# A change to a kernel

A Trainium2 kernel in Tile. Each change is traced through the code before it is run; then its result is given, and at the end why.

## The inputs

From the reference program:

~~~python
kernel_name = 'mk_adj_preln_d2_adj_512_3d8471'
def setup_inputs(seed: int = 0):
    np.random.seed(seed)
    _w = jnp.asarray
    def _rec_inputs():
        import jax
        import jax.numpy as jnp
        _gk = jax.random.key(seed)
        x = -0.0003929 + 0.9999 * jax.random.normal(jax.random.fold_in(_gk, 1), (64, 256, 512), jnp.float32)
        _a = jax.random.bernoulli(jax.random.fold_in(_gk, 2), 0.0625, (256, 256))
        _a = jnp.logical_or(_a, jnp.swapaxes(_a, -1, -2))
        _a = jnp.logical_or(_a, jnp.eye(256, dtype=bool))
        _af = _a.astype(jnp.float32)
        _af = _af * jax.random.uniform(jax.random.fold_in(_gk, 3), (256, 256), jnp.float32, 0.05, 1)
        adj = _af
        return x, adj
    x, adj = _rec_inputs()
    def _L0_gnn_setup():
        import jax, jax.numpy as jnp
        import numpy as np
        B, N, D, O = (8, 4096, 512, 512)
        key = jax.random.key(seed)
        k1, k2, k3, k4 = jax.random.split(key, 4)
        x = jax.random.normal(k1, (B, N, D), dtype=jnp.float32)
        adj = jax.random.uniform(k2, (N, N), dtype=jnp.float32)
        weight = jax.random.normal(k3, (D, O), dtype=jnp.float32) * 0.02
        bias = jax.random.normal(k4, (O,), dtype=jnp.float32) * 0.02
        return {'x': x, 'adj': adj, 'weight': weight, 'bias': bias}
    _L0_gnn_all = _L0_gnn_setup()
    _L0_gnn_in = {k: v for k, v in _L0_gnn_all.items() if k in ('weight', 'bias', )}
    del _L0_gnn_all
    def _L1_gnn_setup():
        import jax, jax.numpy as jnp
        import numpy as np
        B, N, D, H = (4, 2048, 512, 8)
        HD = D // H
        key = jax.random.key(seed)
        ks = jax.random.split(key, 10)
        x = jax.random.normal(ks[0], (B, N, D), dtype=jnp.float32)
        adj = (jax.random.uniform(ks[1], (N, N)) < 0.1).astype(jnp.float32)
        s = 1.0 / np.sqrt(D)
        Wq = jax.random.normal(ks[2], (D, D), dtype=jnp.float32) * s
        Wk = jax.random.normal(ks[3], (D, D), dtype=jnp.float32) * s
        Wv = jax.random.normal(ks[4], (D, D), dtype=jnp.float32) * s
        Wo = jax.random.normal(ks[5], (D, D), dtype=jnp.float32) * s
        bq = jnp.zeros((D,), jnp.float32)
        bk = jnp.zeros((D,), jnp.float32)
        bv = jnp.zeros((D,), jnp.float32)
        bo = jnp.zeros((D,), jnp.float32)
        return {'x': x, 'adj': adj, 'Wq': Wq, 'bq': bq, 'Wk': Wk, 'bk': bk, 'Wv': Wv, 'bv': bv, 'Wo': Wo, 'bo': bo}
    _L1_gnn_all = _L1_gnn_setup()
    _L1_gnn_in = {k: v for k, v in _L1_gnn_all.items() if k in ('Wq', 'bq', 'Wk', 'bk', 'Wv', 'bv', 'Wo', 'bo', )}
    del _L1_gnn_all
    return {
        "x": x,
        "adj": adj,
        "L0_gnn_weight": _L0_gnn_in["weight"],
        "L0_gnn_bias": _L0_gnn_in["bias"],
        "L1_gnn_Wq": _L1_gnn_in["Wq"],
        "L1_gnn_bq": _L1_gnn_in["bq"],
        "L1_gnn_Wk": _L1_gnn_in["Wk"],
        "L1_gnn_bk": _L1_gnn_in["bk"],
        "L1_gnn_Wv": _L1_gnn_in["Wv"],
        "L1_gnn_bv": _L1_gnn_in["bv"],
        "L1_gnn_Wo": _L1_gnn_in["Wo"],
        "L1_gnn_bo": _L1_gnn_in["bo"],
    }
~~~

## The kernel

This version passes the check below.

~~~python
from contextlib import ExitStack
import concourse.bass as bass
import concourse.tile as tile
from concourse import mybir
from concourse.masks import make_identity
from concourse._compat import with_exitstack
F32 = mybir.dt.float32
I32 = mybir.dt.int32
AF = mybir.ActivationFunctionType
ALU = mybir.AluOpType
AX = mybir.AxisListType
P = 128
EPS = 1e-5
SCALE = 1.0 / 8.0
MASKED = -1000000000.0
BOUND = 1.0e22
def load_weight(nc, pool, w, name):
    t = pool.tile([P, w.shape[0] // P, w.shape[1]], F32, name=name)
    nc.scalar.dma_start(t, w.rearrange("(c p) o -> p c o", p=P))
    return t
def load_row(nc, pool, b, name):
    t = pool.tile([P, b.shape[0]], F32, name=name)
    nc.scalar.dma_start(t, bass.AP(tensor=b.tensor, offset=b.offset, ap=[[0, P], [1, b.shape[0]]]))
    return t
def load_column(nc, pool, b, name):
    t = pool.tile([P, b.shape[0] // P], F32, name=name)
    nc.scalar.dma_start(t, b.rearrange("(c p) -> p c", p=P))
    return t
def moments(nc, pool, mv, t, src, name):
    st = pool.tile([P, nc.vector.BN_STATS_DIM], F32, tag="st", name=f"st_{name}_{t}")
    nc.vector.bn_stats(st, src)
    nc.vector.bn_aggr(mv[:, t, :], st)
def norm_scales(nc, pool, mhalf, mv, name):
    n = mv.shape[1]
    rs = pool.tile([P, n], F32, tag="rs", name=f"rs_{name}")
    nb = pool.tile([P, n], F32, tag="nb", name=f"nb_{name}")
    nc.vector.tensor_scalar(rs, mv[:, :, 1], EPS, None, op0=ALU.add)
    nc.gpsimd.tensor_tensor(rs, rs, mhalf[:, :n], op=ALU.pow)
    nc.vector.scalar_tensor_tensor(nb, mv[:, :, 0], -1.0, rs, op0=ALU.mult, op1=ALU.mult)
    return rs, nb
def general_path(tc, x, adj, w0, b0, wq, bq, wk, bk, wv, bv, wo, bo, out):
    nc = tc.nc
    B, N, D = x.shape
    H, HD = 8, D // 8
    DC, NT, HP = D // P, N // P, H // 2
    with ExitStack() as ctx:
        const = ctx.enter_context(tc.tile_pool(name="g_const", bufs=1))
        act = ctx.enter_context(tc.tile_pool(name="g_act", bufs=1))
        att = ctx.enter_context(tc.tile_pool(name="g_att", bufs=2))
        small = ctx.enter_context(tc.tile_pool(name="g_small", bufs=2))
        psum = ctx.enter_context(tc.tile_pool(name="g_psum", bufs=1, space=bass.MemoryType.PSUM))
        adj_sb = const.tile([P, NT, N], F32, name="g_adj")
        nc.scalar.dma_start(adj_sb, adj.rearrange("(t p) m -> p t m", p=P))
        w0_sb = load_weight(nc, const, w0, "g_w0")
        wq_sb = load_weight(nc, const, wq, "g_wq")
        wk_sb = load_weight(nc, const, wk, "g_wk")
        wv_sb = load_weight(nc, const, wv, "g_wv")
        wo_sb = load_weight(nc, const, wo, "g_wo")
        b0_r = load_row(nc, const, b0, "g_b0")
        bv_r = load_row(nc, const, bv, "g_bv")
        bo_r = load_row(nc, const, bo, "g_bo")
        bq_c = load_column(nc, const, bq, "g_bq")
        bk_c = load_column(nc, const, bk, "g_bk")
        ident = const.tile([P, P], F32, name="g_ident")
        make_identity(nc, ident)
        mhalf = const.tile([P, NT], F32, name="g_mhalf")
        nc.vector.memset(mhalf, -0.5)
        adjT = const.tile([P, NT, N], F32, name="g_adjT")
        pa = psum.tile([P, NT, N], F32, tag="mm", name="g_pa", bufs=2)
        for k in range(NT):
            for t in range(NT):
                nc.tensor.transpose(pa[:, k, t * P:(t + 1) * P], adj_sb[:, t, k * P:(k + 1) * P], ident)
        nc.vector.tensor_copy(adjT, pa)
        mask = const.tile([P, NT, N], F32, name="g_mask")
        nc.vector.tensor_scalar(mask, adj_sb, -1.0, 1.0, op0=ALU.mult, op1=ALU.add)
        nc.vector.tensor_scalar(mask, mask, MASKED, None, op0=ALU.mult)
        mask_b = mask.rearrange("p t m -> p (t m)")[:, None, :].to_broadcast([P, 2, NT * N])
        def body(i):
            xt = act.tile([P, NT, D], F32, name="g_xt")
            nc.sync.dma_start(xt, x[bass.ds(i, 1)].rearrange("b (t p) d -> p (b t) d", p=P))
            mv = small.tile([P, NT, 2], F32, name="g_mv0")
            for t in range(NT):
                moments(nc, small, mv, t, xt[:, t, :], "g0")
            rs, nb = norm_scales(nc, small, mhalf, mv, "g0")
            h = act.tile([P, NT, D], F32, name="g_h")
            for t in range(NT):
                nc.scalar.activation(h[:, t, :], xt[:, t, :], AF.Relu, bias=nb[:, t:t + 1], scale=rs[:, t:t + 1])
            nc.gpsimd.tensor_tensor(xt, xt, b0_r[:, None, :].to_broadcast([P, NT, D]), op=ALU.add)
            yT = act.tile([P, DC, N], F32, name="g_yT")
            for d in range(DC):
                ps = psum.tile([P, N], F32, tag="mm", name=f"g_py{d}", bufs=2)
                for k in range(NT):
                    nc.tensor.matmul(ps, h[:, k, d * P:(d + 1) * P], adjT[:, k, :],
                                     start=(k == 0), stop=(k == NT - 1))
                nc.scalar.copy(yT[:, d, :], ps)
            x1 = act.tile([P, NT, D], F32, name="g_x1")
            mv = small.tile([P, NT, 2], F32, name="g_mv1")
            for t in range(NT):
                ps = psum.tile([P, D], F32, tag="mm", name=f"g_pw{t}", bufs=2)
                for d in range(DC):
                    nc.tensor.matmul(ps, yT[:, d, t * P:(t + 1) * P], w0_sb[:, d, :],
                                     start=(d == 0), stop=(d == DC - 1))
                nc.vector.tensor_tensor(x1[:, t, :], ps, xt[:, t, :], op=ALU.add)
                moments(nc, small, mv, t, x1[:, t, :], "g1")
            rs, nb = norm_scales(nc, small, mhalf, mv, "g1")
            h1T = act.tile([P, DC, N], F32, name="g_h1T")
            for t in range(NT):
                h1 = act.tile([P, D], F32, name="g_h1")
                nc.scalar.activation(h1, x1[:, t, :], AF.Relu, bias=nb[:, t:t + 1], scale=rs[:, t:t + 1])
                ps = psum.tile([P, DC, P], F32, tag="mm", name=f"g_ph{t}", bufs=2)
                for d in range(DC):
                    nc.tensor.transpose(ps[:, d, :], h1[:, d * P:(d + 1) * P], ident)
                nc.vector.tensor_copy(h1T[:, :, t * P:(t + 1) * P], ps)
            nc.gpsimd.tensor_tensor(x1, x1, bo_r[:, None, :].to_broadcast([P, NT, D]), op=ALU.add)
            qk = []
            for w, bias, n in ((wq_sb, bq_c, "q"), (wk_sb, bk_c, "k")):
                o = act.tile([P, HP, N], F32, name=f"g_{n}T")
                for m in range(HP):
                    ps = psum.tile([P, N], F32, tag="mm", name=f"g_p{n}{m}", bufs=2)
                    for d in range(DC):
                        nc.tensor.matmul(ps, w[:, d, m * P:(m + 1) * P], h1T[:, d, :],
                                         start=(d == 0), stop=(d == DC - 1))
                    nc.scalar.activation(o[:, m, :], ps, AF.Identity, bias=bias[:, m:m + 1])
                qk.append(o)
            v = act.tile([P, NT, D], F32, name="g_v")
            for t in range(NT):
                ps = psum.tile([P, D], F32, tag="mm", name=f"g_pv{t}", bufs=2)
                for d in range(DC):
                    nc.tensor.matmul(ps, h1T[:, d, t * P:(t + 1) * P], wv_sb[:, d, :],
                                     start=(d == 0), stop=(d == DC - 1))
                nc.vector.tensor_tensor(v[:, t, :], ps, bv_r, op=ALU.add)
            oT = act.tile([P, HP, N], F32, name="g_oT")
            for hp in range(HP):
                ps = psum.tile([P, 2, NT * N], F32, tag="sc", name=f"g_sc{hp}")
                for t in range(NT):
                    for j in range(2):
                        nc.tensor.matmul(ps[:, j, t * N:(t + 1) * N],
                                         qk[0][j * HD:(j + 1) * HD, hp, t * P:(t + 1) * P],
                                         qk[1][j * HD:(j + 1) * HD, hp, :], start=True, stop=True)
                a = att.tile([P, 2 * NT, N], F32, tag="a", name=f"g_a{hp}")
                nc.vector.scalar_tensor_tensor(a.rearrange("p (j t) m -> p j (t m)", j=2), ps, SCALE, mask_b,
                                               op0=ALU.mult, op1=ALU.add)
                nmax = small.tile([P, 2 * NT], F32, name="g_nmax")
                nc.vector.tensor_reduce(nmax, a, AX.X, ALU.max, negate=True)
                den = small.tile([P, 2 * NT], F32, name="g_den")
                for i4 in range(2 * NT):
                    nc.scalar.activation(a[:, i4, :], a[:, i4, :], AF.Exp, bias=nmax[:, i4:i4 + 1],
                                         accum_out=den[:, i4:i4 + 1])
                rden = small.tile([P, 2 * NT], F32, name="g_rden")
                nc.vector.reciprocal(rden, den)
                for i4 in range(2 * NT):
                    nc.gpsimd.tensor_scalar(a[:, i4, :], a[:, i4, :], rden[:, i4:i4 + 1], None, op0=ALU.mult)
                po = psum.tile([P, N], F32, tag="po", name=f"g_po{hp}")
                aT = att.tile([P, 2, NT, N], F32, tag="aT", name=f"g_aT{hp}")
                for j in range(2):
                    ps = psum.tile([P, NT, N], F32, tag="mm", name=f"g_tr{hp}{j}", bufs=2)
                    for k in range(NT):
                        for t in range(NT):
                            nc.tensor.transpose(ps[:, k, t * P:(t + 1) * P],
                                                a[:, j * NT + t, k * P:(k + 1) * P], ident)
                    nc.scalar.copy(aT[:, j], ps)
                    for k in range(NT):
                        nc.tensor.matmul(po[j * HD:(j + 1) * HD, :], v[:, k, (2 * hp + j) * HD:(2 * hp + j + 1) * HD],
                                         aT[:, j, k, :], start=(k == 0), stop=(k == NT - 1))
                nc.vector.tensor_copy(oT[:, hp, :], po)
            for t in range(NT):
                ps = psum.tile([P, D], F32, tag="mm", name=f"g_pp{t}", bufs=2)
                for c in range(HP):
                    nc.tensor.matmul(ps, oT[:, c, t * P:(t + 1) * P], wo_sb[:, c, :],
                                     start=(c == 0), stop=(c == HP - 1))
                nc.vector.tensor_tensor(x1[:, t, :], ps, x1[:, t, :], op=ALU.add)
            nc.sync.dma_start(out[bass.ds(i, 1)].rearrange("b (t p) d -> p (b t) d", p=P), x1)
        with tc.For_i(0, B, 1) as i:
            body(i)
@with_exitstack
def kernel_body(
    ctx: ExitStack,
    tc: tile.TileContext,
    x: bass.AP,
    adj: bass.AP,
    w0: bass.AP,
    b0: bass.AP,
    wq: bass.AP,
    bq: bass.AP,
    wk: bass.AP,
    bk: bass.AP,
    wv: bass.AP,
    bv: bass.AP,
    wo: bass.AP,
    bo: bass.AP,
    out: bass.AP,
):
    nc = tc.nc
    B, N, D = x.shape
    H, HD = 8, D // 8
    DC = D // P
    NT = N // P
    GB = 2
    T = GB * NT
    GN = GB * N
    NG = B // GB
    HP = H // 2
    assert (N, D, HD, GN) == (256, 512, 64, 512)
    keep = ctx.enter_context(tc.tile_pool(name="keep", bufs=1))
    stats = keep.tile([P, 2, NG * HP], F32, name="stats")
    flag = keep.tile([1, 1], I32, name="flag")
    main = ExitStack()
    const = main.enter_context(tc.tile_pool(name="const", bufs=1))
    xpool = main.enter_context(tc.tile_pool(name="x", bufs=2))
    act = main.enter_context(tc.tile_pool(name="act", bufs=1))
    qkv = main.enter_context(tc.tile_pool(name="qkv", bufs=2))
    att = main.enter_context(tc.tile_pool(name="att", bufs=4))
    small = main.enter_context(tc.tile_pool(name="small", bufs=4))
    psum = main.enter_context(tc.tile_pool(name="psum", bufs=8, space=bass.MemoryType.PSUM))
    main.enter_context(tc.manual_schedule())
    XT, X1, Q, K, V, OT = {}, {}, {}, {}, {}, {}
    def bank(shape, name):
        return psum.tile(shape, F32, tag="bank", name=name)
    clock, later = [0], []
    def after(delay, fn, *args):
        later.append((clock[0] + delay, len(later), fn, args))
    def tick():
        clock[0] += 1
        due = sorted(e for e in later if e[0] <= clock[0])
        later[:] = [e for e in later if e[0] > clock[0]]
        for _, _, fn, args in due:
            fn(*args)
    def load(g):
        XT[g] = xpool.tile([P, T, D], F32, tag="xt", name=f"xt_{g}")
        nc.sync.dma_start(XT[g], x[g * GB:(g + 1) * GB].rearrange("b (t p) d -> p (b t) d", p=P))
    load(0)
    adj_sb = const.tile([P, NT, N], F32, name="adj_sb")
    nc.scalar.dma_start(adj_sb, adj.rearrange("(t p) m -> p t m", p=P))
    w0_sb = load_weight(nc, const, w0, "w0_sb")
    b0_r = load_row(nc, const, b0, "b0_r")
    wq_sb = load_weight(nc, const, wq, "wq_sb")
    bq_c = load_column(nc, const, bq, "bq_c")
    wk_sb = load_weight(nc, const, wk, "wk_sb")
    bk_c = load_column(nc, const, bk, "bk_c")
    wv_sb = load_weight(nc, const, wv, "wv_sb")
    bv_r = load_row(nc, const, bv, "bv_r")
    wo_sb = load_weight(nc, const, wo, "wo_sb")
    bo_r = load_row(nc, const, bo, "bo_r")
    load(1)
    ident = const.tile([P, P], F32, name="ident")
    make_identity(nc, ident)
    mhalf = const.tile([P, T], F32, name="mhalf")
    nc.vector.memset(mhalf, -0.5)
    ones = const.tile([P, HD], F32, name="ones")
    nc.vector.memset(ones, 1.0)
    adjT = const.tile([P, NT, N], F32, name="adjT")
    pa = bank([P, NT, N], "pa")
    for k in range(NT):
        for t in range(NT):
            nc.tensor.transpose(pa[:, k, t * P:(t + 1) * P], adj_sb[:, t, k * P:(k + 1) * P], ident)
    nc.vector.tensor_copy(adjT, pa)
    maskT = const.tile([P, NT, N], F32, name="maskT")
    maskT_f = maskT.rearrange("p k n -> p (k n)")
    top = const.tile([P, N], F32, name="top")
    top_b = top[:, None, :].to_broadcast([P, 2 * NT, N])
    def masks():
        nc.vector.tensor_scalar(maskT, adjT, -1.0, 1.0, op0=ALU.mult, op1=ALU.add)
        nc.vector.tensor_scalar(maskT, maskT, MASKED, None, op0=ALU.mult)
        nc.vector.tensor_scalar(adj_sb, adj_sb, -1.0, 1.0, op0=ALU.mult, op1=ALU.add)
        nc.vector.tensor_scalar(adj_sb, adj_sb, MASKED, None, op0=ALU.mult)
        rowmax = const.tile([P, NT], F32, name="rowmax")
        nc.vector.tensor_reduce(rowmax, adj_sb, AX.X, ALU.max)
        spread = const.tile([P, NT, P], F32, name="spread")
        nc.vector.tensor_copy(spread, rowmax[:, :, None].to_broadcast([P, NT, P]))
        pt = bank([P, N], "pt")
        for t in range(NT):
            nc.tensor.transpose(pt[:, t * P:(t + 1) * P], spread[:, t, :], ident)
        nc.vector.tensor_copy(top, pt)
    H0 = {}
    def ready(g):
        xt = XT[g]
        mv = small.tile([P, T, 2], F32, tag="mv", name=f"mv0_{g}")
        for t in range(T):
            moments(nc, small, mv, t, xt[:, t, :], f"0_{g}")
        rs, nb = norm_scales(nc, small, mhalf, mv, f"0_{g}")
        h = H0[g] = act.tile([P, T, D], F32, tag="h", name=f"h_{g}")
        def relu():
            for t in range(T):
                nc.scalar.activation(h[:, t, :], xt[:, t, :], AF.Relu, bias=nb[:, t:t + 1], scale=rs[:, t:t + 1])
            nc.gpsimd.tensor_tensor(xt, xt, b0_r[:, None, :].to_broadcast([P, T, D]), op=ALU.add)
        return relu
    def pre(g):
        xt, h = XT.pop(g), H0.pop(g)
        yT = act.tile([P, DC, GN], F32, tag="yT", name=f"yT_{g}")
        for d in range(DC):
            ps = bank([P, GN], f"py_{g}_{d}")
            for b in range(GB):
                for k in range(NT):
                    nc.tensor.matmul(ps[:, b * N:(b + 1) * N], h[:, b * NT + k, d * P:(d + 1) * P],
                                     adjT[:, k, :], start=(k == 0), stop=(k == NT - 1))
            nc.scalar.copy(yT[:, d, :], ps)
            yield
        x1 = X1[g] = xpool.tile([P, T, D], F32, tag="x1", name=f"x1_{g}")
        mv = small.tile([P, T, 2], F32, tag="mv", name=f"mv1_{g}")
        h1T = act.tile([P, DC, GN], F32, tag="h1T", name=f"h1T_{g}")
        h1 = {}
        def normed(b):
            s = slice(b * NT, (b + 1) * NT)
            rs, nb = norm_scales(nc, small, mhalf, mv[:, s, :], f"1_{g}_{b}")
            for t in range(b * NT, (b + 1) * NT):
                h1[t] = act.tile([P, D], F32, tag="h1", name=f"h1_{g}_{t}", bufs=4)
                i = t - b * NT
                nc.scalar.activation(h1[t], x1[:, t, :], AF.Relu, bias=nb[:, i:i + 1], scale=rs[:, i:i + 1])
            nc.gpsimd.tensor_tensor(x1[:, s, :], x1[:, s, :], bo_r[:, None, :].to_broadcast([P, NT, D]), op=ALU.add)
        for t in range(T):
            ps = bank([P, D], f"pw_{g}_{t}")
            for d in range(DC):
                nc.tensor.matmul(ps, yT[:, d, t * P:(t + 1) * P], w0_sb[:, d, :],
                                 start=(d == 0), stop=(d == DC - 1))
            nc.vector.tensor_tensor(x1[:, t, :], ps, xt[:, t, :], op=ALU.add)
            moments(nc, small, mv, t, x1[:, t, :], f"1_{g}")
            if t % NT == NT - 1:
                normed(t // NT)
            yield
        yield "wait"
        for t in range(T):
            ps = bank([P, DC, P], f"ph_{g}_{t}")
            for d in range(DC):
                nc.tensor.transpose(ps[:, d, :], h1[t][:, d * P:(d + 1) * P], ident)
            if t % 2:
                nc.vector.tensor_copy(h1T[:, :, t * P:(t + 1) * P], ps)
            else:
                nc.scalar.copy(h1T[:, :, t * P:(t + 1) * P], ps)
        yield "wait"
        q = Q[g] = qkv.tile([P, HP, GN], F32, tag="q", name=f"qT_{g}")
        k = K[g] = qkv.tile([P, HP, GN], F32, tag="k", name=f"kT_{g}")
        for o, w, bias, n in ((q, wq_sb, bq_c, "q"), (k, wk_sb, bk_c, "k")):
            for m in range(HP):
                ps = bank([P, GN], f"p{n}_{g}_{m}")
                for d in range(DC):
                    nc.tensor.matmul(ps, w[:, d, m * P:(m + 1) * P], h1T[:, d, :],
                                     start=(d == 0), stop=(d == DC - 1))
                nc.scalar.activation(o[:, m, :], ps, AF.Identity, bias=bias[:, m:m + 1])
                yield
        v = V[g] = qkv.tile([P, T, D], F32, tag="v", name=f"v_{g}")
        for t in range(T):
            ps = bank([P, D], f"pv_{g}_{t}")
            for d in range(DC):
                nc.tensor.matmul(ps, h1T[:, d, t * P:(t + 1) * P], wv_sb[:, d, :],
                                 start=(d == 0), stop=(d == DC - 1))
            nc.vector.tensor_tensor(v[:, t, :], ps, bv_r, op=ALU.add)
            yield
    def post(g):
        x1, oT = X1.pop(g), OT.pop(g)
        for t in range(T):
            ps = bank([P, D], f"po_{g}_{t}")
            for c in range(HP):
                nc.tensor.matmul(ps, oT[:, c, t * P:(t + 1) * P], wo_sb[:, c, :],
                                 start=(c == 0), stop=(c == HP - 1))
            nc.vector.tensor_tensor(x1[:, t, :], ps, x1[:, t, :], op=ALU.add)
            if t % NT == NT - 1:
                b = t // NT
                nc.sync.dma_start(out[g * GB + b].rearrange("(t p) d -> p t d", p=P),
                                  x1[:, b * NT:(b + 1) * NT, :])
            yield
    A, AS = {}, {}
    def score(g, hp):
        for b in range(GB):
            ps = [bank([P, NT * N], f"sc_{g}_{hp}_{b}_{j}") for j in range(2)]
            for k in range(NT):
                for j in range(2):
                    nc.tensor.matmul(ps[j][:, k * N:(k + 1) * N],
                                     K[g][j * HD:(j + 1) * HD, hp, b * N + k * P:b * N + (k + 1) * P],
                                     Q[g][j * HD:(j + 1) * HD, hp, b * N:(b + 1) * N],
                                     start=True, stop=True)
            a = A[hp, b] = att.tile([P, 2 * NT, N], F32, tag="a", name=f"a_{g}_{hp}_{b}")
            for j in range(2):
                nc.vector.scalar_tensor_tensor(a[:, j * NT:(j + 1) * NT, :].rearrange("p k n -> p (k n)"),
                                               ps[j], SCALE, maskT_f, op0=ALU.mult, op1=ALU.add)
            nc.gpsimd.tensor_tensor(a, a, top_b, op=ALU.subtract)
            after(3 + b, exponent, g, hp, b)
    def exponent(g, hp, b):
        a = A[hp, b]
        nc.scalar.activation(a, a, AF.Exp)
        s = AS[hp, b] = att.tile([P, 2, N], F32, tag="as", name=f"as_{g}_{hp}_{b}", bufs=2)
        a4 = a.rearrange("p (j k) n -> p j k n", j=2)
        nc.gpsimd.tensor_tensor(s, a4[:, :, 0, :], a4[:, :, 1, :], op=ALU.add)
    def attend(g, hp):
        po = bank([P, GN], f"pav_{g}_{hp}")
        pd = bank([P, GN], f"pden_{g}_{hp}")
        for b in range(GB):
            a = A.pop((hp, b))
            for k in range(NT):
                for j in range(2):
                    h = 2 * hp + j
                    nc.tensor.matmul(po[j * HD:(j + 1) * HD, b * N:(b + 1) * N],
                                     V[g][:, b * NT + k, h * HD:(h + 1) * HD], a[:, j * NT + k, :],
                                     start=(k == 0), stop=(k == NT - 1))
        for b in range(GB):
            s = AS.pop((hp, b))
            for j in range(2):
                nc.tensor.matmul(pd[j * HD:(j + 1) * HD, b * N:(b + 1) * N], ones, s[:, j, :],
                                 start=True, stop=True)
        i = g * HP + hp
        den = att.tile([P, GN], F32, tag="den", name=f"den_{g}_{hp}", bufs=2)
        rden = att.tile([P, GN], F32, tag="rden", name=f"rden_{g}_{hp}", bufs=2)
        if hp == 0:
            OT[g] = act.tile([P, HP, GN], F32, tag="oT", name=f"oT_{g}")
        oT = OT[g]
        nc.scalar.activation(den, pd, AF.Identity, accum_out=stats[:, 0, i:i + 1])
        def invert(c):
            nc.vector.reciprocal(rden[:, c * P:(c + 1) * P], den[:, c * P:(c + 1) * P])
        def divide():
            nc.vector.tensor_tensor(oT[:, hp, :], po, rden, op=ALU.mult)
            nc.scalar.activation(den, rden, AF.Identity, accum_out=stats[:, 1, i:i + 1])
        for c in range(4):
            after(1 + c, invert, c)
        after(5, divide)
    def run(gen):
        for s in gen:
            tick()
            return True
        return False
    def steps(gens):
        for s in gens:
            yield from s
    ready(0)()
    first = pre(0)
    run(first)
    masks()
    while run(first):
        pass
    score(0, 0)
    for g in range(NG):
        if g + 2 < NG:
            load(g + 2)
        gens = []
        if g > 0:
            gens.append(post(g - 1))
        relu = None
        if g + 1 < NG:
            relu = ready(g + 1)
            gens.append(pre(g + 1))
        fill = steps(gens)
        for hp in range(HP):
            if hp + 1 < HP:
                score(g, hp + 1)
            elif g + 1 < NG:
                score(g + 1, 0)
            if g == 0 and hp == 0:
                for _ in range(6):
                    tick()
            attend(g, hp)
            tick()
            if hp == 0 and relu:
                after(1, relu)
            if g == 0 and hp == 0:
                for _ in range(4):
                    tick()
            for _ in range(8 if g == 0 and hp == 2 else 7):
                run(fill) or tick()
        while run(fill):
            pass
    while later:
        tick()
    bad = small.tile([P, 2 * NG * HP], F32, tag="bad", name="bad", bufs=1)
    worst = small.tile([P, 1], F32, tag="worst", name="worst")
    nc.vector.tensor_scalar(bad, stats.rearrange("p s i -> p (s i)"), BOUND, None, op0=ALU.is_gt)
    nc.vector.tensor_reduce(worst, bad, AX.X, ALU.max)
    last = post(NG - 1)
    run(last)
    pf = bank([1, 1], "pf")
    nc.tensor.matmul(pf, worst, ones[:, 0:1], start=True, stop=True)
    nc.vector.tensor_copy(flag, pf)
    while run(last):
        pass
    main.close()
    again = nc.values_load(flag[0:1, 0:1], min_val=0, max_val=P)
    with tc.If(again > 0):
        general_path(tc, x, adj, w0, b0, wq, bq, wk, bk, wv, bv, wo, bo, out)
_INS = ['x', 'adj', 'L0_gnn_weight', 'L0_gnn_bias', 'L1_gnn_Wq', 'L1_gnn_bq', 'L1_gnn_Wk', 'L1_gnn_bk',
        'L1_gnn_Wv', 'L1_gnn_bv', 'L1_gnn_Wo', 'L1_gnn_bo']
_OUTS = [((64, 256, 512), 'float32')]
def kernel(**inputs):
    import numpy as _np
    import concourse.bacc as _bacc
    import concourse.tile as _tile
    from concourse import mybir as _mybir
    from concourse.bass_utils import run_bass_kernel_spmd as _run
    nc = _bacc.Bacc("TRN2", target_bir_lowering=False, num_devices=1)
    arrays, args = {}, []
    for name in _INS:
        a = _np.ascontiguousarray(inputs[name])
        arrays[f"in_{name}_dram"] = a
        args.append(nc.dram_tensor(f"in_{name}_dram", a.shape, _mybir.dt.from_np(a.dtype), kind="ExternalInput").ap())
    for i, (shape, dtype) in enumerate(_OUTS):
        dt = _mybir.dt.from_np(_np.dtype(dtype))
        args.append(nc.dram_tensor(f"out_{i}_dram", shape, dt, kind="ExternalOutput").ap())
    with _tile.TileContext(nc) as tc:
        kernel_body(tc, *args)
    r = _run(nc, [arrays], core_ids=[0])
    got = tuple(r.results[0][f"out_{i}_dram"] for i in range(len(_OUTS)))
    return got[0]
~~~

## The check

Each version is built for the chip and then run in the instruction-level simulator with its race detector on. The run must end, and the outputs must be finite and agree with the reference within bounds. A version can fail by a data race, a semaphore race, a deadlock, NaN or inf, wrong values, a read of memory that it has not written, or a refusal by the build. The simulator fills memory that was never written with NaN and refuses most reads of bytes that still belong to an earlier tile. Tile gives a tile its slot at its first write; tiles of one tag take their slots in the order in which the code first writes them, while other ready work may be reordered; a deadlock over slots is found when the kernel is built. The race detector takes semaphore waits and drains, with what follows from them, as order. Queue order serves between TensorE's matmuls and transposes, except in the row-tile case below; on another engine it does not order a compute instruction's write after an earlier compute instruction's read, whatever the distance. It also counts as data races, when nothing orders them, two engines on one PSUM bank and 32-partition quadrant, reads included; two matmuls from different row tiles of one tiling mode into one bank and quadrant; and two Pool instructions in which different Q7 cores both read or both write the same 16 partitions, the cores being counted from each operand's start partition. A wait on an engine's compute instruction covers its earlier compute instructions. Most reads of SBUF or PSUM bytes last written under another tensor's name are refused, padding included.

## Change 1, to the kernel above

~~~diff
--- before.py
+++ after.py
@@ -241,7 +241,6 @@
     bv_r = load_row(nc, const, bv, "bv_r")
     wo_sb = load_weight(nc, const, wo, "wo_sb")
     bo_r = load_row(nc, const, bo, "bo_r")
-    load(1)
     ident = const.tile([P, P], F32, name="ident")
     make_identity(nc, ident)
     mhalf = const.tile([P, T], F32, name="mhalf")
@@ -317,7 +316,6 @@
             if t % NT == NT - 1:
                 normed(t // NT)
             yield
-        yield "wait"
         for t in range(T):
             ps = bank([P, DC, P], f"ph_{g}_{t}")
             for d in range(DC):
@@ -326,7 +324,7 @@
                 nc.vector.tensor_copy(h1T[:, :, t * P:(t + 1) * P], ps)
             else:
                 nc.scalar.copy(h1T[:, :, t * P:(t + 1) * P], ps)
-        yield "wait"
+        yield
         q = Q[g] = qkv.tile([P, HP, GN], F32, tag="q", name=f"qT_{g}")
         k = K[g] = qkv.tile([P, HP, GN], F32, tag="k", name=f"kT_{g}")
         for o, w, bias, n in ((q, wq_sb, bq_c, "q"), (k, wk_sb, bk_c, "k")):
@@ -416,46 +414,41 @@
             tick()
             return True
         return False
-    def steps(gens):
-        for s in gens:
-            yield from s
     ready(0)()
+    load(1)
     first = pre(0)
     run(first)
     masks()
     while run(first):
         pass
+    ready(1)()
     score(0, 0)
+    for _ in range(4):
+        tick()
+    SHARE = (3, 5, 8, 5)
     for g in range(NG):
         if g + 2 < NG:
             load(g + 2)
-        gens = []
-        if g > 0:
-            gens.append(post(g - 1))
-        relu = None
-        if g + 1 < NG:
-            relu = ready(g + 1)
-            gens.append(pre(g + 1))
-        fill = steps(gens)
+        last = g + 1 == NG
+        out_proj = post(g - 1) if g > 0 else iter(())
+        layers = iter(()) if last else pre(g + 1)
         for hp in range(HP):
             if hp + 1 < HP:
                 score(g, hp + 1)
-            elif g + 1 < NG:
+            elif not last:
                 score(g + 1, 0)
-            if g == 0 and hp == 0:
-                for _ in range(6):
-                    tick()
             attend(g, hp)
             tick()
-            if hp == 0 and relu:
-                after(1, relu)
-            if g == 0 and hp == 0:
-                for _ in range(4):
+            if hp == HP - 1 and g + 2 < NG:
+                after(1, ready(g + 2))
+            while hp == 0 and run(out_proj):
+                pass
+            if last:
+                for _ in range(5):
                     tick()
-            for _ in range(8 if g == 0 and hp == 2 else 7):
-                run(fill) or tick()
-        while run(fill):
-            pass
+                continue
+            for _ in range(SHARE[hp]):
+                assert run(layers)
     while later:
         tick()
     bad = small.tile([P, 2 * NG * HP], F32, tag="bad", name="bad", bufs=1)
~~~

### Trace

**Step 1. The diff, hunk by hunk.** Sizes: `NG` = 32, `T` = 4, `HP` = 4, `DC` = 4.
- Hunk 1 removes the early `load(1)` (tag `xt`, 2 slots, sync queue).
- Hunk 2 removes the `yield "wait"` between the `pw_` loop and the `ph_` transposes; `pre` has one step fewer.
- Hunk 3 turns the second `yield "wait"` into `yield`.
- Hunk 4 drops `steps`, puts `load(1)` after `ready(0)()`, and adds `ready(1)()` and four ticks around `score(0, 0)`. It moves `ready(g + 2)` to `hp == 3`, runs `post(g - 1)` whole at `hp == 0`, deals out `pre(g + 1)` by `SHARE` under an `assert`, and gives the last group five ticks per `hp`. It touches the emission order for tags `xt`, `h`, `mv`, `rs`, `nb`, `x1`, `oT`, `q`, `k`, `v`, `a`, `as`, `den`, `rden` and `bank`, among others. No tile shape, `bufs`, operand or engine changes, so no space sum is needed.

**Step 2. Does `assert run(layers)` hold?** The yields of `pre` are: 1–4 `yT`, 5–8 `pw_`, 9 transposes, 10–13 `q`, 14–17 `k`, 18–21 `v`. That is 21, and `SHARE` sums to 3 + 5 + 8 + 5 = 21. Nothing follows the last `yield`, so no instruction is lost. `run` ignores the yielded value, which closes hunk 3. The removed yield carried only a tick; step 9 reads `h1[t]`, written by `normed` in steps 6 and 8.

**Step 3. Does `score(g + 1, 0)` read unwritten `q` or `k`?** It is emitted at the head of `hp = 3`, after 3 + 5 + 8 = 16 steps. It reads `K[g][..., hp, ...]` and `Q[g][..., hp, ...]` for group g+1 with `hp = 0`, written in steps 14 and 10. `k[:, 3, :]` (step 17) and `v` (18–21) are written during `hp = 3`. `attend(g + 1, 0)` reads `v` in the next trip and `score(g + 1, 3)` later still. With `bufs=2`, `q` of g+1 takes the slot of g−1, whose last reader was emitted in trip g−1.

**Step 4. Has `exponent` run before `attend` pops `AS`?** `after(3 + b, exponent, ...)` needs four ticks between a `score` and its `attend`.
- Prologue: `score(0, 0)`, then four ticks. Exactly 4.
- g = 0, `hp = 0`: `score(0, 1)` at clock c, one `tick()`, no tick from the empty `out_proj`, three steps: c+4. `exponent(0, 1, 1)` is due at c+4 and fires, since `due` takes `e[0] <= clock[0]`.
- `hp` = 1, 2, 3: 6, 9 and 6 ticks. Middle trip g = 15, `hp = 0`: 1 + 4 + 3 = 8.
- g = 31: 10 ticks at `hp = 0`, then 6 each.

Every pop finds its key. The two `as` slots are rewritten three or more ticks after the `attend` that read them, and the four `a` slots hold two heads' pairs at most.

**Step 5. The late `divide` of (0, 0).** `after(5, divide)` is due at c+5, but `hp = 0` of g = 0 ends at c+4. So `score(0, 2)` and `attend(0, 1)` are emitted while `pav_0_0`, `den_0_0` and `rden_0_0` are live. Can a slot wait close a cycle?
- `den` has `bufs=2`: `den_0_1` takes the second slot. `den_0_2` comes at c+10, after `divide`.
- `rden_0_1` is first written at c+5 into the second slot.
- Banks: `pden_0_0` has its only reader in `attend(0, 0)`, and `py_1_0` to `py_1_2` are read by `nc.scalar.copy` in their own steps. What can be live is `pav_0_0`, four `sc_0_2_*`, `pav_0_1` and `pden_0_1`: 7 of 8.
- `sc_0_2_1_1` is the ninth bank tile counted from `pav_0_0`. Were it bound to that bank, its VectorE reader would stand ahead of the `divide` that frees it. Tile hands out slots from the free pool at first write, and four earlier banks are released by ScalarE instructions emitted before it, so another bank is at hand. How `tc.manual_schedule()` picks among free slots is not in the printed lines.

On the printed lines the count stays under the pool size.

**Step 6. Banks in the other trips.** At `hp = 2`: `pav`, `pden`, four `ph_` banks in step 9, then one bank per step, each read inside its step; at most 6 are certain to overlap. At g > 0, `hp = 0`: `pav`, `pden` and one `po_` bank per step. Only `pav` ever has a reader deferred past its step, and after g = 0, `hp = 0` its `divide` fires before the next `score`. The two row tiles of `score` still write separate tiles `ps[j]`, which matters because the Trainium skill, "PSUM — Partial Sum Buffer", states that different row tiles must not access one bank at once.

**Step 7. `oT`, one slot.** `post(g - 1)` needs `divide` of (g−1, 3): due at c+5, and `hp = 3` has six ticks. `oT_g` is created in `attend(g, 0)` but first written by `divide` at c+5. The ticks are c+1, then c+2 to c+5 after the four `post` steps. The tick c+5 follows the fourth step, so all sixteen matmuls reading `oT_{g-1}` are emitted before that write. The final `post(NG - 1)` follows `while later`. The name `last` is rebound only after the loop.

**Step 8. `xt`, `h` and the statistics.** `load(1)` precedes `ready(1)()`, which reads `XT[1]`. `load(g + 2)` at the head of trip g takes the slot of `xt_g`, last read in step 8 of `pre(g)`, in the prologue or trip g−1. `ready(g + 2)` at `hp = 3` covers groups 2 to 31 for g = 0 to 29, and the prologue covers 0 and 1. Its `relu` fires at the next tick and writes `h_{g+2}`; `h` has one slot, and `h_{g+1}` was last read in step 4 at `hp = 1`. In the prologue `h_1` follows the whole of `pre(0)`. `xt += b0_r` is still applied once per group, after the Relu reads, with Tile ordering the GpSimd write. `rs` and `nb` are consumed one tick after they are written, well within four slots.

**Step 9. `x1` and `stats`.** `x1_{g+1}` is first written in step 5 at `hp = 1`, after `post(g - 1)` has emitted its stores, so two slots suffice. All 128 `attend` calls and their `divide` calls run, so both halves of `stats` are written before `bad` reads them. The arithmetic is unchanged.

**Step 10. Forecast.** No fault was found that is certain, and none that the printed lines make possible. The riskiest new place is g = 0, `hp = 1`, where `pav_0_0` stays live across `score(0, 2)` and `attend(0, 1)`. It is closed by `bufs=8` on the `psum` pool against 7 live banks, and by `bufs=2` on `den` and `rden`. The two exact counts, 21 steps and four ticks, both hold. The version is expected to pass; the remaining risk is a slot deadlock found at build.

Verdict before the run: it passes the check (chance of passing: 84 in 100).

### Result

The version passed the check. It also gave the right result on a Trainium2 chip.

## Why change 1 passed

A near version deadlocked:

~~~text
DeadlockException: Deadlock detected!
Tile oT_31_13772 (needed by I-13790, InstTensorTensor from kernel.py::407) is waiting for a slot of tag 'oT' of pool 'act' (bufs=1); all of that tag's slots are held by oT_30_13366.
Tile sc_31_3_0_1_13849 (needed by I-13851, InstMatmult from kernel.py::365) is waiting for a slot of tag 'bank' of pool 'psum' (bufs=8); all of that tag's slots are held by pav_31_0_13756, pav_31_1_13812, po_30_1_13830, sc_31_2_0_0_13792, sc_31_2_0_1_13793, sc_31_2_1_0_13802, sc_31_2_1_1_13803, sc_31_3_0_0_13848.
If the tiles on a line above must be live at the same time, raise bufs= for their tag or give some of them another tag.
[cut]
~~~

From that version to this one:

~~~diff
--- before.py
+++ after.py
@@ -442,11 +442,10 @@
             if hp == HP - 1 and g + 2 < NG:
                 after(1, ready(g + 2))
+            while hp == 0 and run(out_proj):
+                pass
             if last:
-                run(out_proj)
-                for _ in range(6):
+                for _ in range(5):
                     tick()
                 continue
-            while hp == 0 and run(out_proj):
-                pass
             for _ in range(SHARE[hp]):
                 assert run(layers)
~~~

The tightest place is tag `oT`. Pool `act` has `bufs=1`, so `oT_g` gets its slot only after all 16 matmuls of `post(g - 1)` have read `oT_{g-1}`. Its first write is the VectorE multiply in `divide`, due five ticks after `attend(g, 0)`. The line `while hp == 0 and run(out_proj)` stands ahead of `if last`. The four `post` steps bring ticks 2 to 5, so the last reader is emitted just before `divide` fires, in group 31 too.

The near version reached that line only for earlier groups. For g = 31 it ran one `run(out_proj)` per `hp`, so `divide` was emitted after 4 of the 16 readers. The message shows I-13790 waiting for the slot held by `oT_30`.

All eight banks it lists are freed by VectorE reads: `pav_31_0` by that `divide` itself, and `pav_31_1`, `po_30_1`, four `sc_31_2_*` and `sc_31_3_0_0` by reads emitted after it. So I-13851 gets no bank, and the last two steps of `post(30)`, which would free `oT_30`, are emitted after it on TensorE. The cycle likely closes through queue order under `tc.manual_schedule()`, whose lines are not printed.

The rule comes from the code and the message: under `tc.manual_schedule()`, in a one-slot tag, no reader of the old tile may be emitted behind an instruction of its engine that waits, directly or through other slots, for the new tile's first write. The message's advice to raise `bufs` was not run.

The trace in hindsight. Step 7 decided it. Its count (ticks c+2 to c+5, sixteen matmuls before `divide`) holds, and the near version broke exactly there. Step 10 named g = 0, `hp = 1` as riskiest and listed two exact counts, leaving out this third one, which has no spare tick.

Step 5 rested on unprinted `tc.manual_schedule()` behaviour. The pass settles that no slot deadlock arises there. The near message supports free-slot allocation: `po_30_1`, tenth bank tile counted from `pav_31_0`, held a bank while `pav_31_0` was still live. Step 8 relied on Tile ordering the `xt` write after the Relu reads; the race detector raised nothing.

To carry over. When a hand-scheduled pipeline is re-dealt or its last trip gets its own branch, count ticks in that trip for each `bufs=1` tag. Confirm that every reader of the old tile is emitted before the deferred first write of the new one.
